# A change to a kernel

A Trainium2 kernel in Tile for eight cores. Each change is traced through the code before it is run; then its result is given, and at the end why.

## The inputs

From the reference program:

~~~python
kernel_name = 'mk_recurrent_d1_jaxref_r8_11203b'
_drawn_inputs = setup_float32
def setup_float32(seed: int=0):
    np.random.seed(seed)
    _w = jnp.asarray
    def _L0_attn_setup():
        import jax, jax.numpy as jnp
        import numpy as np
        B, S, E, H = (2, 256, 512, 32)
        D = E // H
        ROPE_BASE = 10000.0
        MASK_VAL = -66504.0
        def _rope(x, cos, sin):
            x1, x2 = jnp.split(x, 2, axis=-1)
            return jnp.concatenate([x1 * cos - x2 * sin, x2 * cos + x1 * sin], axis=-1)
        key = jax.random.key(0)
        k1, k2, k3, k4, k5 = jax.random.split(key, 5)
        return {'hidden_states': jax.random.normal(k1, (B, S, E), dtype=jnp.float32), 'qkv_w': jax.random.normal(k2, (E, 3 * E), dtype=jnp.float32) * 0.02, 'qkv_b': jax.random.normal(k3, (3 * E,), dtype=jnp.float32) * 0.02, 'out_w': jax.random.normal(k4, (E, E), dtype=jnp.float32) * 0.02, 'out_b': jax.random.normal(k5, (E,), dtype=jnp.float32) * 0.02}
    _L0_attn_in = _L0_attn_setup()
    def _L0_ffn_setup():
        import jax, jax.numpy as jnp
        import numpy as np
        LORA_SCALE = 16.0 / jnp.sqrt(16.0)
        TOP_K = 2
        key = jax.random.key(0)
        k1, k2, k3, k4 = jax.random.split(key, 4)
        B_, S, D, O, E, R = (4, 256, 512, 512, 4, 16)
        x = jax.random.normal(k1, (B_, S, D), dtype=jnp.float32)
        router_w = jax.random.normal(k2, (E, D), dtype=jnp.float32) * 0.02
        A = jax.random.normal(k3, (E, R, D), dtype=jnp.float32) * 0.02
        B = jax.random.normal(k4, (O,), dtype=jnp.float32)
        B = jax.random.normal(k4, (E, O, R), dtype=jnp.float32) * 0.02
        return {'x': x, 'router_w': router_w, 'A': A, 'B': B}
    _L0_ffn_in = _L0_ffn_setup()
    _d = {'L0_attn_hidden_states': _L0_attn_in['hidden_states'], 'L0_attn_qkv_w': _L0_attn_in['qkv_w'], 'L0_attn_qkv_b': _L0_attn_in['qkv_b'], 'L0_attn_out_w': _L0_attn_in['out_w'], 'L0_attn_out_b': _L0_attn_in['out_b'], 'L0_ffn_router_w': _L0_ffn_in['router_w'], 'L0_ffn_A': _L0_ffn_in['A'], 'L0_ffn_B': _L0_ffn_in['B']}
    _x0 = _d['L0_attn_hidden_states']
    _d['L0_attn_hidden_states'] = jax.random.normal(jax.random.fold_in(jax.random.key(0), 1), (4, 256, 512), dtype=_x0.dtype)
    del _x0
    return _d
def setup_float32(seed=0):
    import zlib
    import numpy as np
    out = dict(_drawn_inputs(seed))
    spreads = {}
    factors = {'L0_attn_qkv_w': 8.0,
     'L0_attn_qkv_b': 8.0,
     'L0_attn_out_w': 8.0,
     'L0_attn_out_b': 33.827,
     'L0_ffn_router_w': 8.0,
     'L0_ffn_A': 8.0,
     'L0_ffn_B': 8.0}
    for name, (base, spread) in spreads.items():
        noise = np.random.default_rng([zlib.crc32(name.encode()), seed]).standard_normal(out[name].shape)
        drawn = base * np.exp(spread * noise) if base else spread * noise
        out[name] = jnp.asarray(drawn.astype(out[name].dtype))
    for name, factor in factors.items():
        out[name] = (out[name] * factor).astype(out[name].dtype)
    return out
def setup_inputs():
    return {k: jnp.asarray(v).astype(jnp.bfloat16) for k, v in setup_float32(0).items()}
~~~

## The kernel

This version passes the check below.

~~~python
import numpy as np
import ml_dtypes
import concourse.bass as bass
import concourse.tile as tile
from concourse import mybir
from concourse.libnrt import PhysicalAddress, get_dma_mask_from_physical, logical_to_physical_core_id
from contextlib import ExitStack
BF = mybir.dt.bfloat16
F32 = mybir.dt.float32
ALU = mybir.AluOpType
ACT = mybir.ActivationFunctionType
AX = mybir.AxisListType
ET = mybir.EngineType
C_SHIFT = 42.0
EARLY = 32.0
MASK4 = -66504.0 * 4
Z_LO, Z_HI = 1e-32, 1e34
ALL_GOOD = 0x45800000
def input_shard_spec():
    return {"L0_attn_hidden_states": (("core_a", "core_b"), None, None)}
def _bf_as_f32(a):
    return np.ascontiguousarray(a, dtype=np.float32).astype(ml_dtypes.bfloat16).view(np.float32)
def _tables():
    inv = 1.0 / 10000.0 ** (np.arange(8) / 8.0)
    ang = np.arange(256)[:, None] * inv[None, :]
    cos, sin = np.cos(ang), np.sin(ang)
    full = np.concatenate([cos, cos, -sin, sin], axis=1).astype(np.float32)
    p = np.arange(128)
    cst = np.zeros((128, 66), np.float32)
    cst[:, 0:32] = full[:128]
    cst[:, 32:64] = full[128:]
    cst[:, 64] = (p // 16) % 2 == 0
    cst[:, 65] = (p // 16) % 2 == 1
    static = np.concatenate([_bf_as_f32(np.eye(128)), cst], axis=1)
    dyn = []
    k = np.arange(128)[:, None]
    q = np.arange(64)[None, :]
    for h in range(2):
        rope = full[h::2]
        mask = (k <= 2 * q + h).astype(np.float32)
        m = (1.0 - mask) * MASK4
        early = m + np.where(2 * q + h < 8, EARLY * 4, 0.0) * mask
        dyn.append(np.concatenate([_bf_as_f32(m), _bf_as_f32(early), rope], axis=1))
    return static, np.concatenate(dyn, axis=0)
def kernel(tc, ins, outs):
    nc = tc.nc
    out = outs[0]
    x = ins["L0_attn_hidden_states"]
    wv = ins["L0_attn_qkv_w"][:, :].rearrange("(c p) n -> p c n", p=128)
    static_np, dyn_np = _tables()
    static_d = nc.inline_tensor(static_np, name="tab_static")
    dyn_d = nc.inline_tensor(dyn_np, name="tab_dyn")
    with ExitStack() as es:
        sb = es.enter_context(tc.tile_pool(name="sb", bufs=1))
        ps = es.enter_context(tc.tile_pool(name="ps", bufs=2, space=bass.MemoryType.PSUM))
        pb = es.enter_context(tc.tile_pool(name="pb", bufs=4, space=bass.MemoryType.PSUM))
        def S2(name):
            return ps.tile([128, 1024], F32, tag="s", name=name)
        def B1(name, shape, dt):
            return pb.tile(shape, dt, tag="b", name=name)
        def T(shape, dt, name):
            return sb.tile(shape, dt, name=name)
        sched = es.enter_context(tc.manual_schedule(engines={ET.PE, ET.Activation, ET.DVE, ET.Pool, ET.SP}))
        xs = T([128, 2, 512], BF, "xs")
        nc.sync.dma_start(out=xs[:, 0, :], in_=x[0, 0:128, :])
        nc.sync.dma_start(out=xs[:, 1, :], in_=x[0, 128:256, :])
        stt = T([128, 130], F32, "stt")
        nc.sync.dma_start(out=stt[:], in_=static_d[:, :])
        ident = stt[:, 0:64].bitcast(BF)
        cst = stt[:, 64:130]
        wk = [T([128, 4, 256], BF, f"wk{i}") for i in range(2)]
        wq = [T([128, 4, 256], BF, f"wq{i}") for i in range(2)]
        wvv = T([128, 4, 512], BF, "wvv")
        wo = T([128, 4, 512], BF, "wo")
        def load_w(t, c0, n):
            nc.sync.dma_start(out=t[:], in_=wv[:, :, c0:c0 + n])
        load_w(wk[0], 512, 256)
        load_w(wq[0], 0, 256)
        xo = T([128, 512], BF, "xo")
        dyn = T([128, 96], F32, "dyn")
        mneg = dyn[:, 0:32].bitcast(BF)
        mnege = dyn[:, 32:64].bitcast(BF)
        ropeq = dyn[:, 64:96]
        load_w(wk[1], 768, 256)
        load_w(wq[1], 256, 256)
        ones = T([128, 128], BF, "ones")
        nc.gpsimd.memset(ones[:], 1.0)
        vaug = T([128, 2, 32, 17], BF, "vaug")
        nc.gpsimd.memset(vaug[:, :, :, 16:17], 1.0)
        bias = T([128, 1536], BF, "bias")
        nc.vector.memset(bias[:, 0:1024], 0.0)
        bias_o = T([128, 512], BF, "bias_o")
        e0 = T([128, 128], BF, "e0")
        nc.gpsimd.dma_start(out=bias[0:1, 0:1536], in_=ins["L0_attn_qkv_b"][:].unsqueeze(0))
        hG = nc.gpsimd.partition_id() % 2
        arw = T([68, 512], BF, "arw")
        nc.gpsimd.dma_start(out=arw[0:64, :], in_=ins["L0_ffn_A"][:, :, :].rearrange("e r f -> (e r) f"))
        nc.gpsimd.dma_start(out=arw[64:68, :], in_=ins["L0_ffn_router_w"][:, :])
        bb = T([128, 4, 64], BF, "bb")
        every = [T([128, 8, 256], BF, f"every{u}") for u in range(2)]
        epst = T([128, 1], F32, "epst")
        nc.vector.memset(epst[:], -C_SHIFT)
        half = T([128, 2], F32, "half")
        nc.vector.memset(half[:], 0.5)
        wz = T([128, 512], BF, "wz")
        nc.vector.memset(wz[:], 0.0)
        md = T([128, 72], F32, "md")
        nc.vector.memset(md[:, 68:72], -3e38)
        sdL = T([128, 3, 128], BF, "sdL")
        nc.vector.memset(sdL[:], 0.0)
        one1 = T([1, 128], BF, "one1")
        nc.vector.memset(one1[:], 1.0)
        ptL = T([128, 2, 4, 512], BF, "ptL")
        ptH = T([128, 2, 4, 4, 128], BF, "ptH")
        for i in range(2):
            nc.vector.memset(ptH[:, i, :, :, 0:64], 0.0)
        warm = T([128, 1], F32, "warm")
        nc.scalar.activation(out=warm[:], in_=epst[:], func=ACT.Exp)
        hP = nc.scalar.partition_id() % 2
        nc.scalar.dma_start(out=xo[:], in_=x[0, :, :].rearrange("(p h) e -> p h e", h=2)[:, bass.ds(hP, 1), :].rearrange("p h e -> p (h e)"))
        nc.scalar.dma_start(out=dyn[:], in_=dyn_d[bass.ds(hP * 128, 128), :])
        sA0 = S2("pj0")
        sB0 = S2("pj1")
        def filler(n):
            for i in range(n):
                nc.tensor.matmul(sB0[:, 512:1024], lhsT=wz[:, 0:128], rhs=wz[:], start=True, stop=True)
        filler(6)
        mv = T([128, 3, 2], F32, "mv")
        sdb = T([128, 3], BF, "sdb")
        rstd = T([128, 3], F32, "rstd")
        ve = T([128, 3], F32, "ve")
        sd = T([128, 3], F32, "sd")
        xc = T([128, 2, 512], BF, "xc")
        xcT = [T([128, 4, 128], BF, f"xcT{i}") for i in range(2)]
        xqT = T([128, 4, 128], BF, "xqT")
        tabs = T([128, 3, 32], F32, "tabs")
        stats = [T([128, 6], F32, f"st{i}") for i in range(3)]
        bvT = T([128, 4], F32, "bvT")
        rows = B1("rows", [128, 512], F32)
        def transp(srcs, name, p0=0, rows=128, cols=128):
            t = B1(name, [128, 4, 128], BF)
            for c, s in enumerate(srcs):
                nc.tensor.transpose(t[0:cols, c, 0:rows], s, ident[p0:p0 + rows, p0:p0 + rows])
            return t
        def sd_row(i):
            nc.tensor.matmul(rows[0:1, 128 * i:128 * i + 128], lhsT=sdb[:, i:i + 1], rhs=ident, start=True, stop=True)
        def sd_evac(i, n=1):
            nc.scalar.copy(out=sdL[0:1, i:i + n, :], in_=rows[0:1, 128 * i:128 * (i + n)].rearrange("o (n q) -> o n q", n=n))
        def ln_stats(i, src):
            nc.vector.bn_stats(out=stats[i][:], in_=src)
        def ln_mean(i):
            nc.vector.bn_aggr(out=mv[:, i, :], in_=stats[i][:])
        def ln_center(i, src):
            nc.vector.tensor_scalar(out=xc[:, i, :], in0=src, scalar1=mv[:, i, 0:1], scalar2=None, op0=ALU.subtract)
        def ln_var(i):
            nc.vector.tensor_scalar(out=ve[:, i:i + 1], in0=mv[:, i, 1:2], scalar1=1e-5, scalar2=None, op0=ALU.add)
        def ln_pow(i, n):
            c = slice(i, i + n)
            nc.gpsimd.tensor_tensor(out=sd[:, c], in0=ve[:, c], in1=half[:, 0:n], op=ALU.pow)
        def ln_sd(i, n):
            nc.scalar.copy(out=sdb[:, i:i + n], in_=sd[:, i:i + n])
        def ln_rstd(i, n):
            nc.vector.reciprocal(out=rstd[:, i:i + n], in_=sd[:, i:i + n])
        def tab_prep(i, tab):
            nc.vector.tensor_scalar(out=tabs[:, i, :], in0=tab, scalar1=rstd[:, i:i + 1], scalar2=None, op0=ALU.mult)
        def xc_T(i):
            t = transp([xc[:, i, c * 128:(c + 1) * 128] for c in range(4)], f"txc{i}")
            nc.scalar.copy(out=xcT[i][:], in_=t[:])
        def xq_half(i):
            nc.gpsimd.tensor_copy(out=xqT[:, :, 64 * i:64 * i + 64],
                                  in_=xcT[i][:].rearrange("p c (q h) -> p c q h", h=2)[:, :, :, bass.ds(hG, 1)].rearrange("p c q h -> p c (q h)"))
        KT = [[T([128, 2, 128], BF, f"KT{i}{kt}") for kt in range(2)] for i in range(2)]
        QT = [T([128, 2, 2, 128], BF, f"QT{i}") for i in range(2)]
        x0, x1, xq = (lambda c: xcT[0][:, c, :]), (lambda c: xcT[1][:, c, :]), (lambda c: xqT[:, c, :])
        def proj_mm(o, xT, wt):
            for c in range(4):
                nc.tensor.matmul(o, lhsT=xT(c), rhs=wt[:, c, :], start=(c == 0), stop=False)
        def proj_bias(o, ti, bcol):
            nc.tensor.matmul(o, lhsT=sdL[:, ti, :], rhs=bias[:, bcol:bcol + 256], start=False, stop=True)
        def proj(o, xT, wt, ti, bcol):
            proj_mm(o, xT, wt)
            proj_bias(o, ti, bcol)
        def rope(o, ti, name, add=nc.gpsimd, between=None):
            tab = tabs[:, ti, :]
            t1 = T([128, 256], F32, f"t1{name}")
            t2 = T([128, 16, 16], F32, f"t2{name}")
            ro = T([128, 256], BF, f"ro{name}")
            pv = o.rearrange("p (h d) -> p h d", d=16)
            nc.vector.tensor_tensor(out=t1[:].rearrange("p (h d) -> p h d", d=16), in0=pv,
                                    in1=tab[:, 0:16].unsqueeze(1).to_broadcast([128, 16, 16]), op=ALU.mult)
            if between is not None:
                between()
            for s in range(2):
                nc.vector.tensor_tensor(out=t2[:, :, 8 * s:8 * s + 8], in0=pv[:, :, 8 - 8 * s:16 - 8 * s],
                                        in1=tab[:, 16 + 8 * s:24 + 8 * s].unsqueeze(1).to_broadcast([128, 16, 8]), op=ALU.mult)
            add.tensor_tensor(out=ro[:], in0=t1[:], in1=t2[:].rearrange("p h d -> p (h d)"), op=ALU.add)
            return ro
        def tr2(ro, name):
            t = B1(name, [128, 2, 128], BF)
            for g in range(2):
                nc.tensor.transpose(t[:, g, :], ro[:, g * 128:g * 128 + 128], ident)
            return t
        def q_evac(i, s, t, on_act):
            if on_act:
                nc.scalar.activation(out=QT[i][:, s, :, :], in_=t[:], func=ACT.Copy, scale=cst[:, 64 + s:65 + s])
            else:
                nc.vector.tensor_scalar(out=QT[i][:, s, :, :], in0=t[:], scalar1=cst[:, 64 + s:65 + s], scalar2=None, op0=ALU.mult)
        arT = T([128, 4, 68], BF, "arT")
        xoT = T([128, 4, 128], BF, "xoT")
        bT = T([64, 512], BF, "bT")
        bb2 = T([128, 4, 4, 16], BF, "bb2")
        for i in range(2):
            ln_stats(i, xs[:, i, :])
            ln_mean(i)
            ln_center(i, xs[:, i, :])
            ln_var(i)
            if i == 0:
                ln_pow(0, 1)
                nc.gpsimd.dma_start(out=bb[:], in_=ins["L0_ffn_B"][:, :, :].rearrange("e (p c) r -> p e (c r)", p=128))
                nc.gpsimd.memset(wvv[0:1, 0, 0:1], 0.0)
                load_w(wvv, 1024, 512)
                nc.sync.dma_start(out=wo[:], in_=ins["L0_attn_out_w"][:, :].rearrange("(c p) n -> p c n", p=128))
                for e_ in every:
                    nc.sync.dma_start(out=e_[:].rearrange("p r f -> p (r f)").rearrange("p (a f) -> p a f", a=4),
                                      in_=wz[:].unsqueeze(1).to_broadcast([128, 4, 512]))
        ln_rstd(0, 1)
        ln_stats(2, xo[:])
        tab_prep(0, cst[:, 0:32])
        xc_T(0)
        ln_sd(0, 1)
        ln_mean(2)
        ln_var(2)
        xq_half(0)
        ln_pow(1, 2)
        filler(2)
        sd_row(0)
        sd_evac(0)
        xc_T(1)
        xq_half(1)
        nc.gpsimd.memset(bias_o[:], 0.0)
        nc.gpsimd.memset(e0[:], 0.0)
        nc.gpsimd.memset(e0[0:1, :], 1.0)
        k00 = sA0[:, 0:256]
        proj_mm(k00, x0, wk[0])
        proj_bias(k00, 0, 512)
        def own_scale():
            tab_prep(2, ropeq)
        rok00 = rope(k00, 0, "k00")
        ln_sd(1, 2)
        ln_rstd(1, 2)
        k10 = B1("k10", [128, 512], F32)[:, 0:256]
        proj(k10, x0, wk[1], 0, 768)
        rok10 = rope(k10, 0, "k10", between=own_scale)
        for c in range(4):
            nc.tensor.matmul(rows[:, 384 + c:385 + c], lhsT=bias[0:1, 1024 + 128 * c:1152 + 128 * c], rhs=one1[0:1, 0:1], start=True, stop=True)
        sd_row(2)
        sd_evac(2)
        q0 = sB0[:, 0:256]
        proj(q0, xq, wq[0], 2, 0)
        sd_row(1)
        sd_evac(1)
        nc.scalar.copy(out=bvT[:], in_=rows[:, 384:388])
        roq0 = rope(q0, 2, "q0", add=nc.vector)
        tab_prep(1, cst[:, 32:64])
        nc.gpsimd.dma_start(out=bias_o[0:1, :], in_=ins["L0_attn_out_b"][:].unsqueeze(0))
        nc.gpsimd.tensor_single_scalar(bb2[:], bb[:].rearrange("p e (c r) -> p c e r", c=4), 2.0, op=ALU.mult)
        m01 = T([128, 64], BF, "m01")
        nc.gpsimd.tensor_single_scalar(m01[:], mneg, -1.0, op=ALU.is_ge)
        txo = transp([xo[:, c * 128:(c + 1) * 128] for c in range(4)], "txo")
        nc.scalar.copy(out=xoT[:], in_=txo[:])
        tar = transp([arw[:, c * 128:(c + 1) * 128] for c in range(4)], "tar", rows=68)
        nc.scalar.copy(out=arT[:], in_=tar[:, :, 0:68])
        k01 = B1("k01", [128, 512], F32)[:, 0:256]
        proj(k01, x1, wk[0], 1, 512)
        def mask_pe(o, m):
            nc.tensor.matmul(o, lhsT=ident, rhs=m.unsqueeze(1).to_broadcast([128, 4, 64]),
                             start=True, stop=False, skip_group_check=True)
        def qk(o, i, j, gi, kt, q0, start=False):
            nc.tensor.matmul(o, lhsT=KT[i][kt][32 * j:32 * j + 32, gi, :], rhs=QT[i][32 * j:32 * j + 32, :, gi, q0:128],
                             start=start, stop=True, skip_group_check=True)
        def lo_mask(i, jp):
            t = S2(f"sL{i}{jp}")
            for ji in range(2):
                mask_pe(t[:, ji * 512:ji * 512 + 512].rearrange("p (n q) -> p n q", q=128)[:, :, 0:64], mnege)
            return t
        def lo_qk(t, i, jp):
            for gi in range(2):
                for ji in range(2):
                    b0 = ji * 512 + gi * 256
                    qk(t[:, b0:b0 + 256], i, jp * 2 + ji, gi, 0, 0)
            nc.scalar.activation(out=ptL[:, i, 2 * jp:2 * jp + 2, :], in_=t[:].rearrange("p (j x) -> p j x", j=2),
                                 func=ACT.Exp, bias=epst[:], scale=0.25)
        def hi(i, jp, on_pe=True):
            t = S2(f"sH{i}{jp}")
            if on_pe:
                for ji in range(2):
                    mask_pe(t[:, ji * 512:ji * 512 + 256].rearrange("p (n q) -> p n q", q=64), mneg)
            for gi in range(2):
                for ji in range(2):
                    b0 = ji * 512 + gi * 128
                    qk(t[:, b0:b0 + 128], i, jp * 2 + ji, gi, 1, 64, start=(gi == 0 and not on_pe))
            v = ptH[:, i, 2 * jp:2 * jp + 2, :, 64:128]
            nc.scalar.activation(out=v, in_=t[:].rearrange("p (j g q) -> p j g q", j=2, q=64)[:, :, 0:4, :],
                                 func=ACT.Exp, bias=epst[:], scale=0.25)
            return v
        def mask_after(v):
            v = v.rearrange("p j g q -> p (j g) q")
            nc.gpsimd.tensor_tensor(out=v, in0=v, in1=m01[:].unsqueeze(1).to_broadcast([128, 8, 64]), op=ALU.mult)
        def tr_into(t, ro):
            for g in range(2):
                nc.tensor.transpose(t[:, g, :], ro[:, g * 128:g * 128 + 128], ident)
        def q_both(i, t):
            q_evac(i, 0, t, False)
            q_evac(i, 1, t, False)
        tk00 = tr2(rok00, "tk00")
        nc.scalar.copy(out=KT[0][0][:], in_=tk00[:])
        sL00 = lo_mask(0, 0)
        tq0 = tr2(roq0, "tq0")
        q_both(0, tq0)
        rok01 = rope(k01, 1, "k01")
        tk10 = B1("tk10", [128, 2, 128], BF)
        tk01 = B1("tk01", [128, 2, 128], BF)
        q1 = B1("q1", [128, 512], F32)[:, 0:256]
        proj(q1, xq, wq[1], 2, 256)
        lo_qk(sL00, 0, 0)
        sL01 = lo_mask(0, 1)
        lo_qk(sL01, 0, 1)
        roq1 = rope(q1, 2, "q1", add=nc.vector)
        k11 = B1("k11", [128, 512], F32)[:, 0:256]
        proj_mm(k11, x1, wk[1])
        tr_into(tk01, rok01)
        proj_bias(k11, 1, 768)
        nc.vector.tensor_copy(out=KT[0][1][:], in_=tk01[:])
        tr_into(tk10, rok10)
        nc.vector.tensor_copy(out=KT[1][0][:], in_=tk10[:])
        tq1 = tr2(roq1, "tq1")
        q_both(1, tq1)
        rok11 = rope(k11, 1, "k11")
        vh0 = hi(0, 0, False)
        f = B1("ffn", [128, 512], F32)
        top = T([128, 8], F32, "top")
        dlt = T([128, 4], F32, "dlt")
        sel = T([128, 4], F32, "sel")
        eg = T([128, 4], F32, "eg")
        gs = T([128, 1], F32, "gs")
        gm = T([128, 64], BF, "gm")
        sL10 = lo_mask(1, 0)
        lo_qk(sL10, 1, 0)
        vh1 = hi(0, 1, False)
        for c in range(4):
            nc.tensor.matmul(f[:, 0:68], lhsT=xoT[:, c, :], rhs=arT[:, c, :], start=(c == 0), stop=(c == 3))
        for c in range(4):
            nc.tensor.matmul(f[:, 128:196], lhsT=ones[:], rhs=arT[:, c, :], start=(c == 0), stop=(c == 3))
        nc.vector.tensor_scalar(out=md[:, 0:68], in0=f[:, 128:196], scalar1=mv[:, 2, 0:1], scalar2=None, op0=ALU.mult)
        nc.vector.tensor_tensor(out=md[:, 0:68], in0=f[:, 0:68], in1=md[:, 0:68], op=ALU.subtract)
        nc.vector.max(out=top[:], in_=md[:, 64:72])
        nc.vector.tensor_scalar(out=dlt[:], in0=md[:, 64:68], scalar1=top[:, 0:1], scalar2=rstd[:, 2:3], op0=ALU.subtract, op1=ALU.mult)
        nc.vector.tensor_scalar(out=sel[:], in0=md[:, 64:68], scalar1=top[:, 1:2], scalar2=None, op0=ALU.is_ge)
        tbb = transp([bb2[:, c, :, :].rearrange("p e r -> p (e r)") for c in range(4)], "tbb", cols=64)
        nc.vector.tensor_copy(out=bT[:].rearrange("k (p c) -> k c p", c=4), in_=tbb[0:64, :, :])
        tk11 = B1("tk11", [128, 2, 128], BF)
        def v_mm(t, i, cs):
            for c in cs:
                nc.tensor.matmul(t[:], lhsT=(x0 if i == 0 else x1)(c), rhs=wvv[:, c, :], start=(c == 0), stop=(c == 3))
        def v_evac(t, i):
            nc.vector.tensor_scalar(out=vaug[:, i, :, 0:16], in0=t[:].rearrange("p (h d) -> p h d", d=16),
                                    scalar1=rstd[:, i:i + 1], scalar2=None, op0=ALU.mult)
        vp0 = B1("vp0", [128, 512], F32)
        v_mm(vp0, 0, (0,))
        sL11 = lo_mask(1, 1)
        lo_qk(sL11, 1, 1)
        nc.scalar.activation(out=eg[:], in_=dlt[:], func=ACT.Exp)
        tr_into(tk11, rok11)
        nc.vector.tensor_copy(out=KT[1][1][:], in_=tk11[:])
        v_mm(vp0, 0, (1, 2, 3))
        mask_after(vh0)
        mask_after(vh1)
        v_evac(vp0, 0)
        nc.vector.scalar_tensor_tensor(out=eg[:], in0=eg[:], scalar=1.0, in1=sel[:], op0=ALU.mult, op1=ALU.mult, accum_out=gs[:])
        nc.vector.reciprocal(out=gs[:], in_=gs[:])
        nc.vector.tensor_scalar(out=eg[:], in0=eg[:], scalar1=gs[:], scalar2=rstd[:, 2:3], op0=ALU.mult, op1=ALU.mult)
        nc.vector.tensor_tensor(out=gm[:].rearrange("p (e r) -> p e r", e=4), in0=md[:, 0:64].rearrange("p (e r) -> p e r", e=4),
                                in1=eg[:].unsqueeze(2).to_broadcast([128, 4, 16]), op=ALU.mult)
        mask_after(hi(1, 0, False))
        hi(1, 1)
        vp1 = B1("vp1", [128, 512], F32)
        v_mm(vp1, 1, range(4))
        nc.scalar.activation(out=vaug[:, 1, :, 0:16], in_=vp1[:].rearrange("p (h d) -> p h d", d=16), func=ACT.Copy, scale=rstd[:, 1:2])
        cc = es.enter_context(tc.collective(replica_groups=[list(range(8))], shared_outs=[e[:] for e in every], sems=2))
        ctx = T([128, 32, 16], BF, "ctx")
        ctxT = T([128, 4, 128], BF, "ctxT")
        good = T([128, 32], BF, "good")
        flag = T([1, 2], F32, "flag")
        fjunk = T([1, 32], F32, "fjunk")
        def pv_lo(o, i, js, first=True):
            for j in js:
                for gs_ in range(4):
                    hh = (gs_ // 2) * 8 + j * 2 + gs_ % 2
                    nc.tensor.matmul(o[:, hh, :], lhsT=ptL[:, i, j, gs_ * 128:gs_ * 128 + 128], rhs=vaug[:, 0, i * 16 + hh, :],
                                     start=(first and j == js[0] and gs_ == 0), stop=False, skip_group_check=True)
        def pv_hi(o, i, js):
            for j in js:
                for gs_ in range(4):
                    hh = (gs_ // 2) * 8 + j * 2 + gs_ % 2
                    nc.tensor.matmul(o[:, hh, :], lhsT=ptH[:, i, j, gs_, :], rhs=vaug[:, 1, i * 16 + hh, :],
                                     start=False, stop=True, skip_group_check=True)
        rz = T([128, 2, 16], F32, "rz")
        def norm(o, i):
            nc.vector.reciprocal(out=rz[:, i, :], in_=o[:, :, 16])
            r = rz[:].rearrange("p i h -> p (i h)")
            if i == 1:
                nc.vector.tensor_scalar(out=good[:], in0=r, scalar1=1.0 / Z_HI, scalar2=None, op0=ALU.is_ge)
            nc.vector.tensor_tensor(out=ctx[:, i * 16:i * 16 + 16, :], in0=o[:, :, 0:16],
                                    in1=rz[:, i, :].unsqueeze(2).to_broadcast([128, 16, 16]), op=ALU.mult)
            if i == 1:
                nc.vector.scalar_tensor_tensor(out=good[:], in0=r, scalar=1.0 / Z_LO, in1=good[:], op0=ALU.is_le, op1=ALU.mult)
        def ctx_evac(c, t, on_act=False):
            if on_act:
                nc.scalar.activation(out=ctxT[:, c, :], in_=t, func=ACT.Identity, bias=bvT[:, c:c + 1])
            else:
                nc.vector.tensor_scalar(out=ctxT[:, c, :], in0=t, scalar1=bvT[:, c:c + 1], scalar2=None, op0=ALU.add)
        def ctx_T(i, engines):
            cf = ctx[:].rearrange("p h d -> p (h d)")
            if i:
                ts = [B1(f"tctx{2 + c}", [128, 128], BF)[:] for c in range(2)]
            else:
                t = B1("tctx01", [128, 2, 128], BF)
                ts = [t[:, c, :] for c in range(2)]
            for c in range(2):
                nc.tensor.transpose(ts[c], cf[:, (2 * i + c) * 128:(2 * i + c + 1) * 128], ident)
            for c in range(2):
                ctx_evac(2 * i + c, ts[c], engines[c])
        o0 = B1("pv0", [128, 16, 17], F32)
        pv_lo(o0, 0, range(4))
        o1 = B1("pv1", [128, 16, 17], F32)
        pv_lo(o1, 1, range(4))
        tg = B1("tg", [128, 512], BF)
        nc.tensor.transpose(tg[0:64, 0:128], gm[:], ident)
        gmT = T([64, 128], BF, "gmT")
        nc.vector.tensor_copy(out=gmT[:], in_=tg[0:64, 0:128])
        pv_hi(o0, 0, range(4))
        norm(o0, 0)
        dl = S2("delta")[:, 0:512]
        nc.tensor.matmul(dl, lhsT=gmT[:], rhs=bT[:], start=True, stop=True)
        th = T([128, 512], F32, "th")
        nc.scalar.activation(out=th[:], in_=dl, func=ACT.Tanh)
        pv_hi(o1, 1, (2, 3, 0, 1))
        so = S2("sout")[:, 0:512]
        def out_proj(chs, first):
            if first:
                nc.tensor.matmul(so, lhsT=e0[:], rhs=bias_o[:], start=True, stop=False)
            for ch in chs:
                nc.tensor.matmul(so, lhsT=ctxT[:, ch, :], rhs=wo[:, ch, :], start=False, stop=(ch == 3))
        out_proj((), True)
        ctx_T(0, (True, True))
        norm(o1, 1)
        ctx_T(1, (False, True))
        gate = T([128, 512], F32, "gate")
        nc.vector.scalar_tensor_tensor(out=gate[:], in0=th[:], scalar=1.0, in1=dl, op0=ALU.add, op1=ALU.mult)
        out_proj((0,), False)
        fl = B1("flagp", [128, 512], F32)
        nc.tensor.matmul(fl[0:1, 0:32], lhsT=ones[:, 0:1], rhs=good[:], start=True, stop=True)
        nc.scalar.activation(out=fjunk[:], in_=fl[0:1, 0:32], func=ACT.Copy, accum_out=flag[0:1, 0:1])
        out_proj((1, 2, 3), False)
        fval = nc.values_load(flag[0:1, 0:1].bitcast(mybir.dt.int32), engines=(ET.PE, ET.Activation, ET.DVE))
        with tc.If(fval != ALL_GOOD, preferred_fallthrough_block=False):
            fm = T([128, 2, 128], BF, "fm")
            nc.vector.memset(fm[:], MASK4)
            nc.vector.memset(fm[:, 0, 64:128], 0.0)
            nc.vector.tensor_copy(out=fm[:, 0, 0:64], in_=mnege)
            nc.vector.tensor_copy(out=fm[:, 1, 64:128], in_=mneg)
            fs = S2("fs")
            ft = B1("ft", [128, 2, 128], BF)
            fo = B1("fo", [128, 17], F32)
            nm = T([128, 1], F32, "fnm")
            fp = T([128, 256], BF, "fp")
            fpT = T([128, 2, 128], BF, "fpT")
            for hd in range(32):
                i, gi, j, sp = hd // 16, (hd // 8) % 2, (hd % 8) // 2, hd % 2
                for kt in range(2):
                    nc.tensor.matmul(fs[:, kt * 128:kt * 128 + 128], lhsT=fm[:, kt, :], rhs=ident, start=(kt == 0), stop=False,
                                     skip_group_check=True)
                for kt in range(2):
                    nc.tensor.matmul(fs[:, kt * 128:kt * 128 + 128], lhsT=QT[i][32 * j:32 * j + 32, sp, gi, :],
                                     rhs=KT[i][kt][32 * j:32 * j + 32, gi, :], start=False, stop=True, skip_group_check=True)
                nc.vector.tensor_reduce(out=nm[:], in_=fs[:, 0:256], axis=AX.X, op=ALU.max)
                nc.vector.tensor_scalar(out=nm[:], in0=nm[:], scalar1=-0.25, scalar2=None, op0=ALU.mult)
                nc.scalar.activation(out=fp[:], in_=fs[:, 0:256], func=ACT.Exp, bias=nm[:], scale=0.25)
                for kt in range(2):
                    nc.tensor.transpose(ft[:, kt, :], fp[:, kt * 128:kt * 128 + 128], ident)
                nc.vector.tensor_copy(out=fpT[:], in_=ft[:])
                for kt in range(2):
                    nc.tensor.matmul(fo[:], lhsT=fpT[:, kt, :], rhs=vaug[:, kt, hd, :], start=(kt == 0), stop=(kt == 1))
                nc.vector.reciprocal(out=nm[:], in_=fo[:, 16:17])
                nc.vector.tensor_scalar(out=ctx[:, hd, :], in0=fo[:, 0:16], scalar1=nm[:], scalar2=None, op0=ALU.mult)
            for c in range(4):
                nc.tensor.transpose(ft[:, c % 2, :], ctx[:].rearrange("p h d -> p (h d)")[:, c * 128:(c + 1) * 128], ident)
                ctx_evac(c, ft[:, c % 2, :])
            out_proj(range(4), True)
        ys = []
        for u in range(2):
            c = slice(u * 256, u * 256 + 256)
            sg = T([128, 256], BF, f"sg{u}")
            y = T([128, 256], BF, f"y{u}")
            nc.vector.tensor_tensor(out=sg[:], in0=so[:, c], in1=gate[:, c], op=ALU.mult)
            nc.vector.tensor_tensor(out=y[:], in0=sg[:], in1=xo[:, c], op=ALU.add)
            ys.append(y)
        ob = out.rearrange("b (p h) e -> p b h e", h=2)
        nc.sync.dma_start(out=ob[:, 0, 0, 0:256], in_=ys[0][:])
        nc.scalar.dma_start(out=ob[:, 0, 0, 256:512], in_=ys[1][:])
        for arm in tc.SwitchCoreId([ET.Pool], n=128):
            rank = arm.logical % 8
            phys = [logical_to_physical_core_id(arm.logical - rank + r) for r in range(8)]
            masks = [get_dma_mask_from_physical(p, phys[0]) for p in phys]
            if rank == 0:
                cc.wait_entry_barrier(synchronizes=[e[:] for e in every])
                total = sum(bin(m).count("1") for m in masks[1:])
                for u in range(2):
                    cc.wait_inc(cc.sems[u], total, acquire=[every[u][:]])
            else:
                pa = PhysicalAddress.from_phys(phys[0])
                for u in range(2):
                    cc.remote_dma(every[u][:, rank, :], ys[u][:], remote_sem=cc.sems[u], pid=pa.pnc,
                                  routing_id=pa.rid, dma_engine_mask=masks[rank])
        for u in range(2):
            ev = every[u][:].rearrange("p (b h) f -> p b h f", h=2)
            c = slice(u * 256, u * 256 + 256)
            nc.sync.dma_start(out=ob[:, :, 1, c], in_=ev[:, :, 1, :])
            nc.scalar.dma_start(out=ob[:, 1:4, 0, c], in_=ev[:, 1:4, 0, :])
~~~

## The check

Each version is built for the chip and then run in the instruction-level simulator with its race detector on. The run must end, and the outputs must be finite and agree with the reference within bounds. A version can fail by a data race, a semaphore race, a deadlock, NaN or inf, wrong values, a read of memory that it has not written, or a refusal by the build. The simulator fills memory that was never written with NaN and refuses most reads of bytes that still belong to an earlier tile. Tile gives a tile its slot at its first write; tiles of one tag take their slots in the order in which the code first writes them, while other ready work may be reordered; a deadlock over slots is found when the kernel is built.

## Change 1, to the kernel above

~~~diff
--- before.py
+++ after.py
@@ -207,7 +207,8 @@
                 nc.vector.tensor_scalar(out=QT[i][:, s, :, :], in0=t[:], scalar1=cst[:, 64 + s:65 + s], scalar2=None, op0=ALU.mult)
         arT = T([128, 4, 68], BF, "arT")
         xoT = T([128, 4, 128], BF, "xoT")
-        bT = T([64, 512], BF, "bT")
+        bT = T([128, 512], BF, "bT")
+        gm = T([128, 128], BF, "gm")
         bb2 = T([128, 4, 4, 16], BF, "bb2")
         for i in range(2):
             ln_stats(i, xs[:, i, :])
@@ -231,12 +232,13 @@
         ln_mean(2)
         ln_var(2)
         xq_half(0)
-        ln_pow(1, 2)
+        ln_pow(2, 1)
         filler(2)
         sd_row(0)
         sd_evac(0)
         xc_T(1)
         xq_half(1)
+        ln_pow(1, 1)
         nc.gpsimd.memset(bias_o[:], 0.0)
         nc.gpsimd.memset(e0[:], 0.0)
         nc.gpsimd.memset(e0[0:1, :], 1.0)
@@ -246,8 +248,8 @@
         def own_scale():
             tab_prep(2, ropeq)
         rok00 = rope(k00, 0, "k00")
-        ln_sd(1, 2)
-        ln_rstd(1, 2)
+        ln_sd(2, 1)
+        ln_rstd(2, 1)
         k10 = B1("k10", [128, 512], F32)[:, 0:256]
         proj(k10, x0, wk[1], 0, 768)
         rok10 = rope(k10, 0, "k10", between=own_scale)
@@ -257,14 +259,18 @@
         sd_evac(2)
         q0 = sB0[:, 0:256]
         proj(q0, xq, wq[0], 2, 0)
+        ln_sd(1, 1)
         sd_row(1)
         sd_evac(1)
         nc.scalar.copy(out=bvT[:], in_=rows[:, 384:388])
         roq0 = rope(q0, 2, "q0", add=nc.vector)
+        ln_rstd(1, 1)
         tab_prep(1, cst[:, 32:64])
         nc.gpsimd.dma_start(out=bias_o[0:1, :], in_=ins["L0_attn_out_b"][:].unsqueeze(0))
         nc.gpsimd.tensor_single_scalar(bb2[:], bb[:].rearrange("p e (c r) -> p c e r", c=4), 2.0, op=ALU.mult)
         m01 = T([128, 64], BF, "m01")
+        nc.gpsimd.memset(gm[:, 64:128], 0.0)
+        nc.gpsimd.memset(bT[64:128, :], 0.0)
         nc.gpsimd.tensor_single_scalar(m01[:], mneg, -1.0, op=ALU.is_ge)
         txo = transp([xo[:, c * 128:(c + 1) * 128] for c in range(4)], "txo")
         nc.scalar.copy(out=xoT[:], in_=txo[:])
@@ -314,8 +320,8 @@
             q_evac(i, 1, t, False)
         tk00 = tr2(rok00, "tk00")
         nc.scalar.copy(out=KT[0][0][:], in_=tk00[:])
+        tq0 = tr2(roq0, "tq0")
         sL00 = lo_mask(0, 0)
-        tq0 = tr2(roq0, "tq0")
         q_both(0, tq0)
         rok01 = rope(k01, 1, "k01")
         tk10 = B1("tk10", [128, 2, 128], BF)
@@ -343,7 +349,6 @@
         sel = T([128, 4], F32, "sel")
         eg = T([128, 4], F32, "eg")
         gs = T([128, 1], F32, "gs")
-        gm = T([128, 64], BF, "gm")
         sL10 = lo_mask(1, 0)
         lo_qk(sL10, 1, 0)
         vh1 = hi(0, 1, False)
@@ -357,7 +362,7 @@
         nc.vector.tensor_scalar(out=dlt[:], in0=md[:, 64:68], scalar1=top[:, 0:1], scalar2=rstd[:, 2:3], op0=ALU.subtract, op1=ALU.mult)
         nc.vector.tensor_scalar(out=sel[:], in0=md[:, 64:68], scalar1=top[:, 1:2], scalar2=None, op0=ALU.is_ge)
         tbb = transp([bb2[:, c, :, :].rearrange("p e r -> p (e r)") for c in range(4)], "tbb", cols=64)
-        nc.vector.tensor_copy(out=bT[:].rearrange("k (p c) -> k c p", c=4), in_=tbb[0:64, :, :])
+        nc.vector.tensor_copy(out=bT[0:64, :].rearrange("k (p c) -> k c p", c=4), in_=tbb[0:64, :, :])
         tk11 = B1("tk11", [128, 2, 128], BF)
         def v_mm(t, i, cs):
             for c in cs:
@@ -379,12 +384,17 @@
         nc.vector.scalar_tensor_tensor(out=eg[:], in0=eg[:], scalar=1.0, in1=sel[:], op0=ALU.mult, op1=ALU.mult, accum_out=gs[:])
         nc.vector.reciprocal(out=gs[:], in_=gs[:])
         nc.vector.tensor_scalar(out=eg[:], in0=eg[:], scalar1=gs[:], scalar2=rstd[:, 2:3], op0=ALU.mult, op1=ALU.mult)
-        nc.vector.tensor_tensor(out=gm[:].rearrange("p (e r) -> p e r", e=4), in0=md[:, 0:64].rearrange("p (e r) -> p e r", e=4),
+        nc.vector.tensor_tensor(out=gm[:, 0:64].rearrange("p (e r) -> p e r", e=4), in0=md[:, 0:64].rearrange("p (e r) -> p e r", e=4),
                                 in1=eg[:].unsqueeze(2).to_broadcast([128, 4, 16]), op=ALU.mult)
         mask_after(hi(1, 0, False))
         hi(1, 1)
         vp1 = B1("vp1", [128, 512], F32)
-        v_mm(vp1, 1, range(4))
+        v_mm(vp1, 1, (0, 1, 2))
+        tg = B1("tg", [128, 512], BF)
+        nc.tensor.transpose(tg[:, 0:128], gm[:], ident)
+        gmT = T([128, 128], BF, "gmT")
+        nc.vector.tensor_copy(out=gmT[:], in_=tg[:, 0:128])
+        v_mm(vp1, 1, (3,))
         nc.scalar.activation(out=vaug[:, 1, :, 0:16], in_=vp1[:].rearrange("p (h d) -> p h d", d=16), func=ACT.Copy, scale=rstd[:, 1:2])
         cc = es.enter_context(tc.collective(replica_groups=[list(range(8))], shared_outs=[e[:] for e in every], sems=2))
         ctx = T([128, 32, 16], BF, "ctx")
@@ -432,18 +442,14 @@
                 ctx_evac(2 * i + c, ts[c], engines[c])
         o0 = B1("pv0", [128, 16, 17], F32)
         pv_lo(o0, 0, range(4))
-        o1 = B1("pv1", [128, 16, 17], F32)
-        pv_lo(o1, 1, range(4))
-        tg = B1("tg", [128, 512], BF)
-        nc.tensor.transpose(tg[0:64, 0:128], gm[:], ident)
-        gmT = T([64, 128], BF, "gmT")
-        nc.vector.tensor_copy(out=gmT[:], in_=tg[0:64, 0:128])
-        pv_hi(o0, 0, range(4))
-        norm(o0, 0)
         dl = S2("delta")[:, 0:512]
         nc.tensor.matmul(dl, lhsT=gmT[:], rhs=bT[:], start=True, stop=True)
         th = T([128, 512], F32, "th")
         nc.scalar.activation(out=th[:], in_=dl, func=ACT.Tanh)
+        o1 = B1("pv1", [128, 16, 17], F32)
+        pv_lo(o1, 1, range(4))
+        pv_hi(o0, 0, range(4))
+        norm(o0, 0)
         pv_hi(o1, 1, (2, 3, 0, 1))
         so = S2("sout")[:, 0:512]
         def out_proj(chs, first):
@@ -456,10 +462,13 @@
         norm(o1, 1)
         ctx_T(1, (False, True))
         gate = T([128, 512], F32, "gate")
-        nc.vector.scalar_tensor_tensor(out=gate[:], in0=th[:], scalar=1.0, in1=dl, op0=ALU.add, op1=ALU.mult)
+        def gate_half(u):
+            c = slice(u * 256, u * 256 + 256)
+            nc.vector.scalar_tensor_tensor(out=gate[:, c], in0=th[:, c], scalar=1.0, in1=dl[:, c], op0=ALU.add, op1=ALU.mult)
+        gate_half(0)
         out_proj((0,), False)
         fl = B1("flagp", [128, 512], F32)
-        nc.tensor.matmul(fl[0:1, 0:32], lhsT=ones[:, 0:1], rhs=good[:], start=True, stop=True)
+        nc.tensor.matmul(fl[:, 0:32], lhsT=ones[:], rhs=good[:], start=True, stop=True)
         nc.scalar.activation(out=fjunk[:], in_=fl[0:1, 0:32], func=ACT.Copy, accum_out=flag[0:1, 0:1])
         out_proj((1, 2, 3), False)
         fval = nc.values_load(flag[0:1, 0:1].bitcast(mybir.dt.int32), engines=(ET.PE, ET.Activation, ET.DVE))
@@ -469,7 +478,7 @@
             nc.vector.memset(fm[:, 0, 64:128], 0.0)
             nc.vector.tensor_copy(out=fm[:, 0, 0:64], in_=mnege)
             nc.vector.tensor_copy(out=fm[:, 1, 64:128], in_=mneg)
-            fs = S2("fs")
+            fs = B1("fs", [128, 512], F32)
             ft = B1("ft", [128, 2, 128], BF)
             fo = B1("fo", [128, 17], F32)
             nm = T([128, 1], F32, "fnm")
@@ -500,6 +509,8 @@
         ys = []
         for u in range(2):
             c = slice(u * 256, u * 256 + 256)
+            if u == 1:
+                gate_half(1)
             sg = T([128, 256], BF, f"sg{u}")
             y = T([128, 256], BF, f"y{u}")
             nc.vector.tensor_tensor(out=sg[:], in0=so[:, c], in1=gate[:, c], op=ALU.mult)
~~~

### Trace

1. Hunks in order.
 - `bT` grows from 64 to 128 partitions; `gm` is declared early as [128,128] BF.
 - `ln_pow(1, 2)` becomes `ln_pow(2, 1)` and, after `xq_half(1)`, `ln_pow(1, 1)`.
 - `ln_sd` and `ln_rstd` split likewise: column 2 stays, column 1 moves past the q0 projection.
 - Pool memsets of `gm[:, 64:128]` and `bT[64:128, :]` are added.
 - `tq0` (tag b) is written before `sL00` (tag s).
 - The `bT` copy writes `bT[0:64, :]`; the `gm` product writes `gm[:, 0:64]`.
 - `tg` and `gmT` move between chunks 2 and 3 of `vp1`, with 128 rows.
 - `delta` and the Tanh move before `pv_lo(o1, ...)`.
 - `gate` is made in halves, the second after the If.
 - `fl` is written on 128 partitions with `ones[:]`.
 - `fs` moves from tag s (two banks) to tag b (one bank).

2. Statistics columns. Does each reader find its column written? `ln_var(1)` runs on DVE in the setup loop, and `ln_var(2)` follows `ln_mean(2)`; both come before the pow calls. `ln_pow(2,1)` reads `ve[:, 2:3]` and `half[:, 0:1]` and writes `sd[:, 2:3]`. `ln_sd(2,1)` fills `sdb[:, 2:3]` before `sd_row(2)`; `ln_rstd(2,1)` fills `rstd[:, 2:3]` before `own_scale` calls `tab_prep(2, ropeq)`.
 For column 1, `ln_pow(1,1)` precedes `ln_sd(1, 1)`, which stands just before `sd_row(1)`. `ln_rstd(1, 1)` stands just before `tab_prep(1, ...)`. The later readers are `proj_bias` of k01 and k11, through `sdL[:, 1, :]`, the ropes of k01 and k11, through `tabs[:, 1, :]`, and the `vp1` evacuation, through `rstd[:, 1:2]`. Every reader follows its writer in code, so Tile draws the dependency.

3. Can the split make a cycle of waits under manual order? Pool runs `ln_pow(0)`, `xq_half(0)`, `ln_pow(2)`, `xq_half(1)`, `ln_pow(1)`, the memsets, then the rope adds. `xq_half(1)` needs the ACT copy of `xcT[1]`. ACT before that copy has `ln_sd(0)` and `sd_evac(0)`, which need `ln_pow(0)` and the PE's `sd_row(0)`. None of these wait for `ln_pow(1)`. Later, ACT runs `sd_evac(2)`, `ln_sd(1)`, `sd_evac(1)`, `bvT`. `ln_sd(1)` needs only Pool work near the start of its queue. DVE's `ln_rstd(1)` comes after the rope of q0, which depends on neither `sd_row(1)` nor column 1. No arrow runs backwards.

4. `gm` and `bT` coverage. Is every byte of the wider operands written? `gm[:, 0:64]` comes from the DVE product and `gm[:, 64:128]` from the Pool memset. `bT[0:64]` comes from the DVE copy of `tbb[0:64]` and `bT[64:128]` from Pool. The transpose takes [128,128] into `tg[:, 0:128]`, BF out for BF in. `gmT` is [128,128] and is copied whole. Rows 64 to 127 of `gmT` are transposed zeros, and those rows of `bT` are zeros, so the 128-row product equals the old 64-row product with finite terms added as 0. GpSimd touches only SBUF in these memsets, and partition 64 starts a quadrant. The operands are covered and legal.

5. The transpose inside the `vp1` group. Does `tg` clear bits that `vp1` needs? `v_mm(vp1, 1, (0, 1, 2))` opens with start at c=0; chunk 3 has start False. On trn2, the Trainium skill's PSUM page says a first matmul clears bits over its own 2 KiB bank and written quadrants, and that a 2-byte transpose clears likewise. `vp1` is 512 fp32, a full bank, and `tg` is a separate live tile of tag b, hence another bank. The partial sum in `vp1` survives.

6. Tag b slots around there: four slots of one bank. First writes run `ffn`, `tbb`, `vp0`, `tk11`, `vp1`, `tg`, `pv0`, `pv1`, `tctx01`, `tctx2`, `tctx3`, `flagp`.
 At `vp1` the slot is that of `ffn`, whose last reader is the DVE subtract into `md`. `tg` takes the slot of `tbb`, released by the `bT` copy. `pv0` and `pv1` can take those of `vp0` and `tk11`, released by `v_evac` and the `KT[1][1]` copy. `tctx01` follows the release of `vp1` (ACT copy) or `tg` (`gmT` copy).
 Could PE block at `tg` for ever? It waits for `gm` on DVE, whose chain needs the ACT exp of `dlt` and `v_evac(vp0)`. The matmuls behind both precede `tg` on PE, and the ACT exp precedes the `vp1` evacuation, which alone needs chunk 3. The chain ends before it reaches any later PE instruction.

7. `tq0` before `sL00`. The tag b order is unchanged: `txc0`, `rows`, `txc1`, `k10`, `txo`, `tar`, `k01`, `tk00`, `tq0`, `q1`. `tq0` waits for `roq0`, which DVE makes from q0, already issued. `sL00` takes a slot after `pj0` and `pj1`, freed by the ropes of k00 and q0. `lo_qk(sL00, ...)` still follows the masks, so its start-False matmuls accumulate on them.

8. Tag s. After `sH10` and `sH11` come `delta` and then `sout`. `delta` needs the exp of `sH10`, which ACT runs before the Tanh; `sout` needs that of `sH11`. Now `delta` stays live beyond the If, because `gate_half(1)` reads `dl[:, 256:512]`. Would a third s tile block? The only candidate was `fs`, and it reads now `fs = B1("fs", [128, 512], F32)`, so nothing else asks for that tag.

9. Inside the If, tag b must hold `fs`, `ft` and `fo`: three of four slots. Earlier holders `tctx01`, `tctx2`, `tctx3` and `flagp` are all last read before the branch, the last by the `fjunk` activation. `fs` uses columns 0 to 255, 1 KiB of one bank. For head 0, kt=0 starts and clears the bank; kt=1 with start False overwrites its clear columns; the two score matmuls then add. `ft` and `fo` lie in other banks, so their starts leave `fs` alone. The old version used the same half-bank columns, so the narrower tile loses nothing.

10. Flag. `ones[:]` was filled by Pool, `good` is [128,32], and `fl[:, 0:32]` is 128 by 32. Row 0 holds column sums of 128 each; accumulated over 32 columns they give 4096.0, bit pattern 0x45800000, equal to `ALL_GOOD`. The read `fl[0:1, 0:32]` is written.

11. Gate halves. `gate_half(0)` writes columns 0 to 255 before the If. The loop's u=0 reads those; u=1 first calls `gate_half(1)`, then reads 256 to 511. Each call has one PSUM input, `dl`, with `th` in SBUF, which satisfies the one-PSUM-input rule. Tanh and the gate reads share the bank of `dl`, but the gate needs `th`, so ACT finishes first. `th` and `dl` have no writer in the If. The second half therefore has valid data on both branches.

12. Weighing. No step leaves an unwritten byte, a lost partial sum or a cycle. SBUF growth is a few hundred bytes. The riskiest new access is the read of `dl` in `gate_half(1)` after the If, closed by `fs = B1("fs", [128, 512], F32)`, which leaves both s slots to `delta` and `sout`. The forecast is that the version passes; the small remaining doubt lies in how slots are granted across the branch.

Verdict before the run: it passes the check (chance of passing: 90 in 100).

### Result

The version passed the check.

## Why change 1 passed

A near version deadlocked:

~~~text
concourse.bass_interp.DeadlockException: Deadlock detected!
Tile fs_599 (needed by I-593, BassTileConditionalBlock from kernel.py::475) is waiting for a slot of tag 's' of pool 'ps' (bufs=2); all of that tag's slots are held by delta_507, sout_562.
If the tiles on a line above must be live at the same time, raise bufs= for their tag or give some of them another tag.
Core 0, ins I-1068, InstTensorTensor from kernel.py::516 deadlocked waiting for instruction I-1065, InstMatmult from kernel.py::459 to complete in instruction I-1068
[cut]
~~~

From that version to this one:

~~~diff
--- before.py
+++ after.py
@@ -479,5 +479,5 @@
             nc.vector.tensor_copy(out=fm[:, 0, 0:64], in_=mnege)
             nc.vector.tensor_copy(out=fm[:, 1, 64:128], in_=mneg)
-            fs = S2("fs")
+            fs = B1("fs", [128, 512], F32)
             ft = B1("ft", [128, 2, 128], BF)
             fo = B1("fo", [128, 17], F32)
~~~

The easiest break is PSUM slot space inside the `tc.If`. `gate_half(1)` now runs in the final loop and reads `dl[:, c]`, so `delta` stays live across the branch. `so`, the tile `sout`, is read there too. Tag "s" is in pool `ps` with `bufs=2`, so both slots are held while the If body runs.

The near version kept `fs = S2("fs")`. Its message says `fs_599` is "waiting for a slot of tag 's' of pool 'ps' (bufs=2)", all held by "delta_507, sout_562". The later wait, InstTensorTensor I-1068 on InstMatmult I-1065, is likely the final `sg` product waiting for `out_proj` inside the If; the message does not name the tiles.

Here `fs = B1("fs", [128, 512], F32)` asks tag "b", which has four slots. `fs`, `ft` and `fo` need three, and the previous four holders, `tctx01`, `tctx2`, `tctx3` and `flagp`, are last read before the branch. Only 256 fp32 columns of `fs` are used, which fit one bank.

Before change 1 the whole `gate` was computed ahead of the If, so `delta` was dead there and could give `fs` its slot. The rule, that tiles live together need separate slots of their tag, comes from the message.

On a chip. No chip run of this version is shown, and a pass in the simulator leaves that open.

The trace in hindsight. The forecast was right. Steps 8 and 9 decided it: only `delta` and `sout` need tag "s" once `fs` moves, and the If body takes three of four tag "b" slots. The near version's deadlock confirms step 8.

Step 12 is false in "SBUF growth is a few hundred bytes": `gm` grows from 64 to 128 BF columns, which is 128 bytes per partition. `bT` and `gmT` gain partitions only, and the allocator already reserved their bytes on all 128. This does not affect the outcome.

The result settles the doubt in step 12 about slots across the branch: the build granted them. No step rested on left-out lines.

To carry over. When a change moves the last read of a PSUM tile past a conditional block, count that tile as live inside the block and check that every tile first written there still finds a free slot of its tag.
